# A change to a kernel

A Trainium2 kernel in raw Bass. Each change is traced through the code before it is run; then its result is given, and at the end why.

## The inputs

From the reference program:

~~~python
kernel_name = 'mk_xattn_ffn_d1_seqx_r4_0d354f'
~~~

The reference program's inputs, by name, type and shape:

~~~text
x: float32 [4, 512, 256]
ctx_1024: float32 [4, 512, 256]
mask_Bx1x1xS2_ff0: float32 [4, 1, 1, 512]
L0_xattn_W_Q: float32 [16, 256, 64]
L0_xattn_W_K: float32 [16, 256, 64]
L0_xattn_W_V: float32 [16, 256, 64]
L0_xattn_W_O: float32 [16, 64, 256]
L0_xattn_b_Q: float32 [16, 64]
L0_xattn_b_K: float32 [16, 64]
L0_xattn_b_V: float32 [16, 64]
L0_xattn_b_O: float32 [256]
L0_ffn_shared_w1: float32 [512, 256]
L0_ffn_shared_w2: float32 [256, 512]
L0_ffn_expert_w1: float32 [8, 512, 256]
L0_ffn_expert_w2: float32 [8, 256, 512]
L0_ffn_router_w: float32 [8, 256]
L0_ffn_ln_gamma: float32 [256]
L0_ffn_ln_beta: float32 [256]
~~~

## The kernel

This version passes the check below. Parts that the changes do not touch are left out, as marked.

~~~python
from contextlib import ExitStack
import concourse.bass as bass
from concourse import mybir
F32 = mybir.dt.float32
F32R = mybir.dt.float32r
U32 = mybir.dt.uint32
I32 = mybir.dt.int32
ALU = mybir.AluOpType
ACT = mybir.ActivationFunctionType
AX = mybir.AxisListType
P = 128
B, S, D = 4, 512, 256
T = B * S
NT = T // P
# ... lines 15 to 18 left out
QT = S // P
F = 512
FT = F // P
NE = 8
EPS = 1e-5
IGNORE = -1e5
SCALE = float(DH) ** -0.5
# ... lines 26 to 32 left out
T_W = [S - P * j for j in range(QT)]
# ... lines 34 to 39 left out
        def sb(name, shape, dt=F32):
            return ctx.enter_context(nc.sbuf_tensor(name, shape, dt))
# ... lines 42 to 46 left out
def attention_seen_keys(nc, x, ctx_t, mask, wkq, wv, bkq_d, ident_d, zt, xh, xl, lowest, future):
    ctx = ExitStack()
    with ctx:
        def sb(name, shape, dt=F32):
            return ctx.enter_context(nc.sbuf_tensor(name, shape, dt))
        def sem(name):
            return ctx.enter_context(nc.semaphore(name))
# ... lines 54 to 57 left out
        with nc.sbuf_tensor("cin", [P, 2, KT, S], F32) as cin:
            pass
        kqt = sb("kqt", [P, 2, 2, S], F32R)
        ident = sb("ident", [P, P])
        with nc.sbuf_tensor("maskb", [P, B, S], F32) as maskb:
            pass
        vt = sb("vt", [P, B, S])
# ... lines 65 to 76 left out
        kk = sb("kk", [P, 2, 2, 2, S], F32R)
        qq = sb("qq", [P, 2, 2, S], F32R)
# ... lines 79 to 85 left out
        zz = sb("zz", [P, 2, S])
# ... lines 87 to 91 left out
        s_const = sem("s_const")
        s_xin = [sem(f"s_xin{b}") for b in range(B)]
        s_mask, s_fut, s_low, s_tile = sem("s_mask"), sem("s_fut"), sem("s_low"), sem("s_tile")
        s_cin = [sem(f"s_cin{k}") for k in range(2)]
        s_gp, s_tab, passed = sem("s_gp"), sem("s_tab"), sem("passed")
        s_bn, s_agg, s_ve, s_rstd, s_xn = (sem(n) for n in ("s_bn", "s_agg", "s_ve", "s_rstd", "s_xn"))
        s_xt, s_xh, s_xl, s_chi, s_clo = (sem(n) for n in ("s_xt", "s_xh", "s_xl", "s_chi", "s_clo"))
        s_wkq, s_wv, s_skq, s_sv = (sem(n) for n in ("s_wkq", "s_wv", "s_skq", "s_sv"))
        s_proj, s_hi, s_lo = ([sem(f"{n}_{w}") for w in "kqv"] for n in ("s_proj", "s_hi", "s_lo"))
        s_vt = sem("s_vt")
        s_kd, s_qd = ([sem(f"{n}{k}") for k in range(2)] for n in ("s_kd", "s_qd"))
        S_TILES = {0: (0, 1), 2: (2,), 3: (3,)}
        S_PART = (0, 0, 2, 3)
        s_sc, s_max = ({i: sem(f"{n}{i}") for i in S_TILES} for n in ("s_sc", "s_max"))
        s_exp = sem("s_exp")
        s_t, s_ph, s_pl = ([sem(f"{n}{m}") for m in range(3)] for n in ("s_t", "s_ph", "s_pl"))
        s_nm, s_rc, s_nrm, s_z, s_zc, s_za = (sem(n) for n in ("s_nm", "s_rc", "s_nrm", "s_z", "s_zc", "s_za"))
        s_zo = [sem("s_zo0"), sem("s_zo1")]
# ... lines 110 to 149 left out
        def _(sp):
            sp.dma_start(ident[:], ident_d).then_inc(s_const, 16)
            sp.dma_start(bias[:], bkq_d).then_inc(s_const, 16)
            for b in range(B):
                if b < 2:
                    sp.dma_start(xin[:, b], x[b * S:(b + 1) * S, :].rearrange("(t p) d -> p t d", p=P)).then_inc(s_xin[b], 16)
                    sp.dma_start(cin[:, b], ctx_t[:, :, b * S:(b + 1) * S]).then_inc(s_cin[b], 16)
# ... lines 157 to 159 left out
            for b in range(2, B):
                sp.dma_start(xin[:, b], x[b * S:(b + 1) * S, :].rearrange("(t p) d -> p t d", p=P)).then_inc(s_xin[b], 16)
            sp.dma_start(maskb[:], mask.rearrange("b p n -> p b n")).then_inc(s_mask, 16)
            for b in range(2, B):
                sp.wait_ge(s_clo, b - 1)
                sp.dma_start(cin[:, b % 2], ctx_t[:, :, b * S:(b + 1) * S]).then_inc(s_cin[b % 2], 16)
# ... lines 166 to 180 left out
            def z_out(turn, u):
                b = u // 2
                sp.wait_ge(s_za, at(turn, s_za, 2 * u + 2))
                sp.dma_start(zt.rearrange("(a c) p t -> a c p t", c=2)[turn, u % 2, :, b * S:(b + 1) * S], zz[:, u % 2]).then_inc(s_zo[u % 2], 16)
# ... lines 185 to 198 left out
        def _(pool):
# ... lines 200 to 210 left out
            def context_low(b):
                pool.wait_ge(s_chi, b + 1)
                pool.tensor_tensor(cl[:, :, b * S:(b + 1) * S], cin[:, b % 2], ch[:, :, b * S:(b + 1) * S].bitcast(F32),
# ... lines 214 to 241 left out
            for i in range(QT):
                pool.wait_ge(s_tile, i + 1)
                dg = madd[:, :, S_OFF[i] + P * i:S_OFF[i] + P * (i + 1)]
                pool.tensor_tensor(dg, dg, ignore[:].rearrange("p (o n) -> p o n", o=1).to_broadcast([P, B, P]), ALU.add).then_inc(s_tab, 1)
# ... lines 246 to 274 left out
        def _(pe):
# ... lines 276 to 286 left out
            def project(turn, which, u):
# ... lines 288 to 299 left out
                if which == V_:
                    for m in range(2):
                        t = 2 * c + m
                        tokens = slice(b * S + t * P, b * S + (t + 1) * P)
# ... lines 304 to 307 left out
                else:
                    high_in, low_in = (ch, cl) if which == K_ else (xh, xl)
                    tokens = slice(b * S, (b + 1) * S)
# ... lines 311 to 347 left out
            def weighted(turn, u, s):
# ... lines 349 to 354 left out
                for g, (j, p_) in enumerate(terms):
                    last = pe.matmul(zps[:, j * P:S], vv[:, u // 2 % 2, j * 4 + n % 4, :], p_[:, n % 2, T_OFF[j]:T_OFF[j] + T_W[j]],
# ... lines 357 to 379 left out
        def _(act):
            def context_high(b):
                act.wait_ge(s_cin[b % 2], 16 * (b // 2 + 1))
                act.activation(ch[:, :, b * S:(b + 1) * S], cin[:, b % 2], ACT.Copy).then_inc(s_chi, 1)
            def x_high(b):
                act.wait_ge(s_xt, b + 1)
                act.activation(xh[:, :, b * S:(b + 1) * S], pps[:, :, :], ACT.Copy).then_inc(s_xh, 1)
# ... lines 387 to 454 left out
        def _(dve):
            def moments(b):
# ... lines 457 to 463 left out
                dve.tensor_scalar(var_eps[:, b % 2], mv[:, b % 2, :, 1], EPS, None, ALU.add).then_inc(s_ve, 1)
# ... lines 465 to 469 left out
            def x_low(b):
                dve.wait_ge(s_xh, b + 1)
                cols = slice(b * S, (b + 1) * S)
# ... lines 473 to 487 left out
            dve.tensor_scalar(future[:], tilemax[:], IGNORE, W8, ALU.add, ALU.mult).then_inc(s_fut, 1)
            dve.wait_ge(s_tab, B)
            def keys_low(turn, u):
                dve.wait_ge(s_hi[K_], at(turn, s_hi[K_], u + 1))
                dve.scalar_tensor_tensor(out=kqt[:, K_, 1], in0=pps[:, bank(K_, u), :], scalar=bias[:, 2 * turn + u // NU * 2 + u % 2, K_:K_ + 1],
                                         in1=kqt[:, K_, 0].bitcast(F32), op0=ALU.add, op1=ALU.subtract).then_inc(s_lo[K_], 1)
            def queries_low(turn, u):
                dve.wait_ge(s_hi[Q_], at(turn, s_hi[Q_], u + 1))
                dve.scalar_tensor_tensor(out=kqt[:, Q_, 1], in0=pps[:, bank(Q_, u), :], scalar=bias[:, 2 * turn + u // NU * 2 + u % 2, Q_:Q_ + 1],
                                         in1=kqt[:, Q_, 0].bitcast(F32), op0=ALU.add, op1=ALU.subtract).then_inc(s_lo[Q_], 1)
            def masked_max(turn, u, s, i):
# ... lines 499 to 504 left out
                last = dve.tensor_tensor_reduce(out=sc[:, n % NSB, S_OFF[i]:S_OFF[i] + S_W[i]],
                                         in0=sps[:, where, col:col + S_W[i]],
                                         in1=madd[:, b, S_OFF[i]:S_OFF[i] + S_W[i]],
                                         scale=1.0, scalar=-3.0e38, op0=ALU.add, op1=ALU.max,
# ... lines 509 to 529 left out
            def z_add(turn, u, s):
# ... lines 531 to 533 left out
                dve.tensor_tensor(zz[rows, u % 2, :], zps[DH:P, :], zz[rows, u % 2, :], ALU.add).then_inc(s_za, 1)
# ... lines 535 to 559 left out
def attention_all_keys(nc, ap, zt, xh, xl, lowest, future):
    ctx = ExitStack()
    with ctx:
        def sb(name, shape, dt=F32):
            return ctx.enter_context(nc.sbuf_tensor(name, shape, dt))
        def sem(name):
            return ctx.enter_context(nc.semaphore(name))
# ... lines 567 to 572 left out
        mask = sb("mask_a", [P, S])
        past, later = sb("past", [P, S]), sb("later", [P, S])
        w = sb("w_a", [P, 3, KT, P])
        c = sb("c_a", [P, KT, S])
        kqv = sb("kqv", [P, 3, S])
        v = sb("v_a", [P, QT, P])
        sc = sb("sc_a", [P, S])
        mx, nm, rs, rc = (sb(n, [P, 1]) for n in ("mx_a", "nm_a", "rs_a", "rc_a"))
        pt = sb("pt", [P, QT, P])
        zz = sb("zz_a", [P, S])
        pps = ctx.enter_context(nc.psum_tensor("pps_a", [P, 3, S], F32))
        vps = ctx.enter_context(nc.psum_tensor("vps_a", [P, QT, P], F32))
        sps = ctx.enter_context(nc.psum_tensor("sps_a", [P, S], F32))
# ... lines 586 to 588 left out
        a_in, a_gp, a_near, a_count, a_again, passed = (sem(n) for n in (
            "a_in", "a_gp", "a_near", "a_count", "a_again", "a_passed"))
        a_ld, a_kqv, a_copy, a_vt, a_sc, a_vec, a_nm, a_exp, a_p, a_pt, a_ptc, a_z, a_out = (sem(n) for n in (
# ... lines 592 to 596 left out
        def loops(eng, turn):
            eng.wait_ge(a_again, 1)
            n = eng.value_load(again[0:1, 0:1], min_val=0, max_val=1)
            with eng.If(n > 0):
                with eng.Fori(0, HP) as hp:
                    with eng.Fori(0, B) as b:
# ... lines 603 to 666 left out
        def _(dve):
            dve.memset(ones[:], 1.0).then_inc(a_near, 1)
            dve.scalar_tensor_tensor(out=near[:], in0=lowest[:], scalar=-W8 * FAR_BELOW, in1=future[:],
                                     op0=ALU.add, op1=ALU.is_lt).then_inc(a_near, 1)
            dve.wait_ge(a_near, 2)
            dve.tensor_reduce(nears[:], near[:].rearrange("p b i -> p (b i)"), AX.X, ALU.add).then_inc(a_near, 1)
# ... lines 673 to 678 left out
            def turn(hp, b, at):
                done = [0]
                def link(ins):
                    done[0] += 1
                    ins.then_inc(a_vec, 1)
                    dve.wait_ge(a_vec, at(a_vec, done[0]))
# ... lines 685 to 687 left out
                link(dve.tensor_scalar(later[:], mask[:], IGNORE, W8, ALU.add, ALU.mult))
                dve.wait_ge(a_kqv, at(a_kqv, 1))
                for which in (0, 1):
                    dve.tensor_scalar(kqv[:, which, :], pps[:, which, :], bias[:, bass.ds(hp, 1), which], None, ALU.add).then_inc(a_copy, 1)
# ... lines 692 to 694 left out
                for g, (s, i) in enumerate(UNITS):
                    diag = slice(i * P, (i + 1) * P)
                    dve.wait_ge(a_sc, at(a_sc, g + 1))
                    if i:
                        link(dve.tensor_tensor(sc[:, 0:i * P], sps[:, 0:i * P], past[:, 0:i * P], ALU.add))
                    link(dve.tensor_tensor(sc[:, diag], sps[:, diag], seen[:], ALU.mult))
                    link(dve.tensor_tensor(sc[:, diag], sc[:, diag], ignore[:], ALU.add))
                    link(dve.tensor_tensor(sc[:, diag], sc[:, diag], past[:, diag], ALU.add))
# ... lines 703 to 715 left out
NB = NT + NE - 1
NA = NT + NB
NS = NT // 2
def feed_forward(nc, ap, zt, rows_in, rows_out, out):
    with ExitStack() as ctx:
        def sb(name, shape, dt=F32):
            return ctx.enter_context(nc.sbuf_tensor(name, shape, dt))
        keep = {
            "x2": sb("x2", [P, NT, D]),
            "h": sb("h", [P, NT, D]),
            "slot": sb("slot", [P, NT], U32),
            "prob": sb("prob", [P, NT]),
            "expert": sb("expert", [P, NA], I32),
            "six": sb("six", [P, NA - 5], I32),
# ... lines 730 to 735 left out
        route(nc, ap, zt, rows_in, **keep)
        run_experts(nc, rows_in, rows_out, out, **keep)
def route(nc, ap, zt, rows_in, x2, h, slot, prob, expert, six, ident, t1, t2, s1, s2):
    ctx = ExitStack()
    with ctx:
        def sb(name, shape, dt=F32):
            return ctx.enter_context(nc.sbuf_tensor(name, shape, dt))
        def sem(name):
            return ctx.enter_context(nc.semaphore(name))
# ... lines 745 to 750 left out
        hs = sb("hs", [P, KT, S])
# ... lines 752 to 760 left out
        numbers = sb("numbers", [P, NA])
        before = sb("before", [P, P])
# ... lines 763 to 772 left out
        fslot = sb("fslot", [P, NT])
        ended = sb("ended", [P, NB, NE])
        ends_before = sb("ends_before", [P, NB])
        fexp = sb("fexp", [P, NA])
        two = sb("two", [P, NA - 1])
        rest = sb("rest", [P, NA - 5])
# ... lines 779 to 785 left out
        cps = last_ps[:, 256:512].rearrange("p (a t e) -> p a t e", a=2, t=NT)
        r_in, r_gp, r_x, r_bv, r_bo, passed, r_fill = (sem(n) for n in (
            "r_in", "r_gp", "r_x", "r_bv", "r_bo", "r_passed", "r_fill"))
        r_in2, r_x2 = sem("r_in2"), sem("r_x2")
        r_z = [sem("r_z0"), sem("r_z1")]
        r_w = [sem(f"r_w{k}") for k in range(3)]
        r_abs, r_add, r_sum, r_size, r_big, r_t, r_t2 = (sem(n) for n in (
            "r_abs", "r_add", "r_sum", "r_size", "r_big", "r_t", "r_t2"))
        r_o, r_res, r_dve, r_link, r_ve, r_pow, r_n2, r_hg, r_h, r_ht, r_hc, r_log, r_e, r_ez = (sem(n) for n in (
            "r_o", "r_res", "r_dve", "r_link", "r_ve", "r_pow", "r_n2", "r_hg", "r_h", "r_ht", "r_hc", "r_log", "r_e", "r_ez"))
        r_hot, r_cnt, r_tail, r_rows, r_hx = sem("r_hot"), sem("r_cnt"), sem("r_tail"), sem("r_rows"), sem("r_hx")
        NNORM, NSOFT = 2 * QT, 8
        C = {r_z[0]: 32, r_z[1]: 32, r_o: QT, r_res: QT, r_dve: NNORM, r_link: NSOFT, r_ve: 1, r_pow: 1, r_n2: 1, r_hg: 1,
             r_h: 1, r_ht: 1, r_hc: 1, r_hx: 1, r_log: 1, r_e: 1, r_ez: 1,
             r_abs: 3, r_add: 12, r_sum: 3, r_size: 6, r_big: 12, r_t: 3, r_t2: 3}
        WK = 3
        TURNS = (NE + 1) // WK
        assert TURNS * WK == NE + 1 and TURNS == B - 1
        W1 = KT * F
        def at(turn, s, k):
            return turn * C[s] + (C[s] + k)
        def bank(t):
            return t % NO
        def turns(eng, turn):
            with eng.Fori(0, TURNS - 1) as b:
                turn(b, True)
            turn(TURNS - 1, False)
        block = ctx.enter_context(nc.Block())
        @block.sync
        def _(sp):
            for d, s in ((wo, "wo"), (bv, "bv"), (rows, "rows")):
                sp.dma_start(d[:], ap[s]).then_inc(r_in, 16)
            def heads_out(b, tiles=range(QT)):
                zv = zt.rearrange("h p (b t q) -> b t p h q", b=B, q=P)
                for t in tiles:
                    sp.wait_ge(r_o, at(b, r_o, t - 1))
                    sp.dma_start(zs[:, t % 2], zv[b, t]).then_inc(r_z[t % 2], 16)
            def turn(b, more):
                heads_out(b + 1)
            xv = ap["x"].rearrange("(t p) d -> p t d", p=P)
            heads_out(0, (0, 1))
            sp.dma_start(x2[:, 0:QT], xv[:, 0:QT]).then_inc(r_x, 16)
            for d, s in ((ident, "ident"), (wr, "wr")):
                sp.dma_start(d[:], ap[s]).then_inc(r_in2, 16)
            heads_out(0, (2, 3))
            sp.dma_start(x2[:, QT:], xv[:, QT:]).then_inc(r_x2, 16)
            turns(sp, turn)
            sp.wait_ge(r_gp, 1)
            sp.dma_start(rows_in[NS * P:(NS + NB) * P].rearrange("(n p) d -> p n d", p=P),
                         zero[:].rearrange("p (o d) -> p o d", o=1).to_broadcast([P, NB, D])).then_inc(r_fill, 16)
            sp.wait_ge(r_fill, 16)
        @block.gpsimd
        def _(pool):
            for s, c in C.items():
                pool.sem_inc(s, c)
            pool.memset(zero[:], 0.0).then_inc(r_gp, 1)
            pool.memset(neg_half[:], -0.5).then_inc(r_gp, 1)
            pool.memset(ones[:], 1.0).then_inc(r_gp, 1)
            pool.memset(row0[:], 0.0).then_inc(r_gp, 1)
            pool.wait_ge(r_gp, 4)
            pool.memset(row0[0:1, :], 1.0).then_inc(r_gp, 1)
            pool.iota(numbers[:], pattern=[[1, NA]], base=0, channel_multiplier=0,
                      allow_small_or_imprecise_dtypes=True).then_inc(r_gp, 1)
            pool.affine_select(out=before[:], in_=ones[:], compare_op=ALU.is_gt, fill=0.0, base=0,
                               pattern=[[1, P]], channel_multiplier=-1).then_inc(r_gp, 1)
            pool.wait_ge(r_in, 48)
            def power(b):
                pool.wait_ge(r_ve, at(b, r_ve, 1))
                pool.tensor_tensor(rstd[:], ve[:], neg_half[:], ALU.pow).then_inc(r_pow, 1)
            def scale_shift(b):
                hb = h[:].rearrange("p (b t) d -> p b t d", b=B)[:, b]
                wait_alone(pool, r_n2, at(b, r_n2, 1), passed)
                pool.tensor_tensor(hb, hb, rows[:, 1:2, :].to_broadcast([P, QT, D]), ALU.mult).then_inc(r_hg, 1)
                pool.wait_ge(r_hx, at(b, r_hx, 0))
                wait_alone(pool, r_hg, at(b, r_hg, 1), passed)
                pool.tensor_tensor(hx[:], hb, rows[:, 2:3, :].to_broadcast([P, QT, D]), ALU.add).then_inc(r_h, 1)
            def size_sums(b, k):
                a1 = wa[:, 0:W1].rearrange("p (t n) -> p t n", t=KT)
                a2 = wa[:, W1:].rearrange("p (t n) -> p t n", t=FT)
                pool.wait_ge(r_sum, at(b, r_sum, k - 2))
                wait_alone(pool, r_abs, at(b, r_abs, k + 1), passed)
                pool.tensor_tensor(wsum[:, k, 0:F], a1[:, 0], a1[:, 1], ALU.add).then_inc(r_add, 1)
                pool.tensor_tensor(wsum[:, k, F:], a2[:, 0], a2[:, 1], ALU.add).then_inc(r_add, 1)
                for j in range(2, FT):
                    wait_alone(pool, r_add, at(b, r_add, 4 * k + j), passed)
                    pool.tensor_tensor(wsum[:, k, F:], wsum[:, k, F:], a2[:, j], ALU.add).then_inc(r_add, 1)
            def less(b, k):
                wait_alone(pool, r_big, at(b, r_big, 4 * k + 4), passed)
                e = bass.ds(b * WK + k, 1)
                pool.tensor_tensor(t2[:, e].rearrange("p o t n -> p (o t n)"), t2[:, e].bitcast(F32).rearrange("p o t n -> p (o t n)"),
                                   ww[:, k, W1:], ALU.subtract).then_inc(r_t2, 1)
            def load(b, k):
                wait_alone(pool, r_t, at(b, r_t, k - 2), passed)
                wait_alone(pool, r_t2, at(b, r_t2, k - 2), passed)
                pool.dma_start(ww[:, k], ap["w"][b * WK + k]).then_inc(r_w[k], 16)
            def turn(b, more):
                size_sums(b, 2)
# ... lines 883 to 917 left out
            def sizes(b, k):
                pe.wait_ge(r_size, at(b, r_size, 2 * k))
                pe.wait_ge(r_add, at(b, r_add, 4 * k + 4))
                pe.matmul(wps[:, 0, :], ones[:], wsum[:, k, 0:F], start=True, stop=True)
                pe.matmul(wps[:, 1, 0:D], ones[:], wsum[:, k, F:], start=True, stop=True).then_inc(r_sum, 1)
            def logits(b):
                pe.wait_ge(r_h, at(b, r_h, 1))
                pe.wait_ge(r_hc, at(b, r_hc, 0))
                for kt in range(KT):
                    for t in range(QT):
                        last = pe.transpose(hps[:, kt, t * P:(t + 1) * P], hx[:, t, kt * P:(kt + 1) * P], ident[:])
                last.then_inc(r_ht, 1)
                pe.wait_ge(r_hc, at(b, r_hc, 1))
                pe.wait_ge(r_e, at(b, r_e, 0))
                for t in range(QT):
                    for kt in range(KT):
                        last = pe.matmul(rps[:, t, :], hs[:, kt, t * P:(t + 1) * P], wr[:, kt, :], start=(kt == 0), stop=(kt == 1))
                last.then_inc(r_log, 1)
            def turn(b, more):
                sizes(b, 0)
                project(b + 1, (0,))
                sizes(b, 1)
                project(b + 1, (1, 2))
                sizes(b, 2)
                project(b + 1, (3,))
                logits(b)
            pe.wait_ge(r_gp, 5)
            project(0)
            pe.wait_ge(r_in2, 32)
            turns(pe, turn)
            logits(B - 1)
            pe.wait_ge(r_hot, B)
            pe.wait_ge(r_gp, 7)
            pe.matmul(cps[:, 0], before[:], hot[:], start=True, stop=True)
            pe.matmul(cps[:, 1], ones[:], hot[:], start=True, stop=True).then_inc(r_cnt, 1)
        @block.scalar
        def _(act):
            def sizes(b, k):
                act.wait_ge(r_w[k], b * 16 + 16)
                act.wait_ge(r_add, at(b, r_add, 4 * k))
                act.activation(wa[:], ww[:, k], ACT.Abs).then_inc(r_abs, 1)
            def router_in(b, loop_half=False):
                act.wait_ge(r_ht, at(b, r_ht, 1))
                act.wait_ge(r_log, at(b, r_log, 0))
                act.activation(hs[:], hps[:], ACT.Copy).then_inc(r_hc, 1)
                act.activation(h[:].rearrange("p (b t) d -> p b t d", b=B)[:, b], hx[:], ACT.Copy).then_inc(r_hx, 1)
                wait_alone(act, r_hx, at(b, r_hx, 1), passed)
                at_row = b * S if loop_half else (NB * P + b * S)
                act.dma_start(rows_in[bass.ds(at_row, S)].rearrange("(t p) d -> p t d", p=P),
                              h[:].rearrange("p (b t) d -> p b t d", b=B)[:, b]).then_inc(r_rows, 16)
            def router_exp(b):
                act.wait_ge(r_e, at(b, r_e, 1))
                act.activation(small[:, 1], small[:, 0], ACT.Exp).then_inc(r_ez, 1)
            def turn(b, more):
                sizes(b, 2)
                if more:
                    sizes(b + 1, 0)
                router_in(b, more)
                router_exp(b)
                if more:
                    sizes(b + 1, 1)
            sizes(0, 0)
            sizes(0, 1)
            turns(act, turn)
            router_in(B - 1)
            router_exp(B - 1)
            act.wait_ge(r_rows, 16 * B)
        @block.vector
        def _(dve):
            dve.wait_ge(r_in, 48)
            dve.tensor_copy(bvw, bv[:].rearrange("p (h o) -> p h o", o=1).to_broadcast([P, HP, P])).then_inc(r_bv, 1)
            dve.wait_ge(r_bo, 1)
            dve.tensor_tensor(rows[:, 0, :], rows[:, 0, :], wps[:, 1, 0:D], ALU.add).then_inc(r_bv, 1)
            def tile(v, b, t):
                return v[:, bass.ds(b * QT + t, 1), :].rearrange("p o d -> p (o d)")
            def residual(b, t):
                dve.wait_ge(r_o, at(b, r_o, t + 1))
                dve.tensor_tensor(tile(x2, b, t), ops[:, bank(t), 0:D], tile(x2, b, t), ALU.add).then_inc(r_res, 1)
            def norms(b):
                wait_alone(dve, r_res, at(b, r_res, QT), passed)
                for t in range(QT):
                    dve.bn_stats(stats[:, t, :], tile(x2, b, t)).then_inc(r_dve, 1)
                wait_alone(dve, r_dve, at(b, r_dve, QT), passed)
                for t in range(QT):
                    dve.bn_aggr(mv[:, t, :], stats[:, t, :]).then_inc(r_dve, 1)
                dve.wait_ge(r_dve, at(b, r_dve, 2 * QT))
                dve.tensor_scalar(ve[:], mv[:, :, 1], 1.0 + EPS, EPS * EPS, ALU.mult, ALU.add).then_inc(r_ve, 1)
                dve.wait_ge(r_pow, at(b, r_pow, 1))
                for t in range(QT):
                    last = dve.tensor_scalar(tile(h, b, t), tile(x2, b, t), mv[:, t, 0:1], rstd[:, t:t + 1], ALU.subtract, ALU.mult)
                last.then_inc(r_n2, 1)
            def weights(b, k):
                e = bass.ds(b * WK + k, 1)
                sc1, sc2 = s1[:, e, :].rearrange("p o n -> p (o n)"), s2[:, e, :].rearrange("p o n -> p (o n)")
                dve.wait_ge(r_sum, at(b, r_sum, k + 1))
# ... lines 1013 to 1024 left out
            def softmax(b):
                done = [0]
                def link(ins):
                    done[0] += 1
                    ins.then_inc(r_link, 1)
                    dve.wait_ge(r_link, at(b, r_link, done[0]))
# ... lines 1031 to 1040 left out
                link(dve.tensor_reduce(es, e, AX.X, ALU.add))
# ... lines 1042 to 1044 left out
                link(dve.scalar_tensor_tensor(out=cand, in0=below, scalar=float(NE), in1=iota, op0=ALU.mult, op1=ALU.add))
# ... lines 1046 to 1050 left out
                residual(b + 1, 0)
                weights(b, 1)
                residual(b + 1, 1)
                residual(b + 1, 2)
                weights(b, 2)
                residual(b + 1, 3)
                norms(b + 1)
                softmax(b)
            dve.wait_ge(r_x, 16)
            for t in range(QT):
                residual(0, t)
            norms(0)
            dve.wait_ge(r_x2, 16)
            turns(dve, turn)
            softmax(B - 1)
            dve.wait_ge(r_cnt, 1)
            done = [0]
            def link(ins):
                done[0] += 1
                ins.then_inc(r_tail, 1)
                dve.wait_ge(r_tail, done[0])
            rank, total = cps[:, 0], cps[:, 1]
            link(dve.tensor_copy(count[:, 0], total))
            src, dst = 0, 1
            for k in (1, 2, 4, 8):
                link(dve.tensor_copy(count[:, dst, 0:k], count[:, src, 0:k]))
                link(dve.tensor_tensor(count[:, dst, k:], count[:, src, k:], count[:, src, 0:NT - k], ALU.add))
                src, dst = dst, src
            counts = count[:, src, NT - 1, :]
            link(dve.scalar_tensor_tensor(out=filled[:], in0=numbers[:, 0:NT].rearrange("p (o n) -> p o n", o=1).to_broadcast([P, NE, NT]),
                                          scalar=float(P), in1=counts.rearrange("p (n o) -> p n o", o=1).to_broadcast([P, NE, NT]),
                                          op0=ALU.mult, op1=ALU.is_lt))
            link(dve.tensor_reduce(first[:], filled[:], AX.X, ALU.add))
            link(dve.tensor_copy(ends[:, 0], first[:]))
            a, z = 0, 1
            for k in (1, 2, 4):
                link(dve.tensor_copy(ends[:, z, 0:k], ends[:, a, 0:k]))
                link(dve.tensor_tensor(ends[:, z, k:], ends[:, a, k:], ends[:, a, 0:NE - k], ALU.add))
                a, z = z, a
            end = ends[:, a].rearrange("p (o n) -> p o n", o=1)
            link(dve.tensor_tensor(first[:], ends[:, a], first[:], ALU.subtract))
            link(dve.tensor_tensor(pos[:], count[:, src], total, ALU.subtract))
            link(dve.tensor_tensor(pos[:], pos[:], rank, ALU.add))
            link(dve.scalar_tensor_tensor(out=pos[:], in0=first[:].rearrange("p (o n) -> p o n", o=1).to_broadcast([P, NT, NE]),
                                          scalar=float(P), in1=pos[:], op0=ALU.mult, op1=ALU.add))
            link(dve.tensor_tensor(pos[:], pos[:], hot[:], ALU.mult))
            link(dve.tensor_reduce(fslot[:], pos[:], AX.X, ALU.add))
            link(dve.tensor_scalar(slot[:], fslot[:], float(NS * P), None, ALU.add))
            link(dve.tensor_tensor(ended[:], numbers[:, 0:NB].rearrange("p (n o) -> p n o", o=1).to_broadcast([P, NB, NE]),
                                   end.to_broadcast([P, NB, NE]), ALU.is_ge))
            link(dve.tensor_reduce(ends_before[:], ended[:], AX.X, ALU.add))
            link(dve.tensor_scalar(fexp[:], numbers[:], 0.0, None, ALU.mult))
            link(dve.tensor_scalar(fexp[:, NS:NS + NB], ends_before[:], 1.0, float(NE), ALU.add, ALU.min))
            link(dve.tensor_copy(expert[:], fexp[:]))
            link(dve.scalar_tensor_tensor(out=two[:], in0=fexp[:, 1:], scalar=16.0, in1=fexp[:, 0:NA - 1], op0=ALU.mult, op1=ALU.add))
            link(dve.scalar_tensor_tensor(out=rest[:], in0=two[:, 4:], scalar=256.0, in1=two[:, 2:NA - 3], op0=ALU.mult, op1=ALU.add))
            link(dve.scalar_tensor_tensor(out=six[:], in0=rest[:], scalar=256.0, in1=two[:, 0:NA - 5], op0=ALU.mult, op1=ALU.add))
            assert done[0] == TAIL, done[0]
TAIL = 33
def run_experts(nc, rows_in, rows_out, out, x2, h, slot, prob, expert, six, ident, t1, t2, s1, s2):
    ctx = ExitStack()
    with ctx:
        def sb(name, shape, dt=F32):
            return ctx.enter_context(nc.sbuf_tensor(name, shape, dt))
        def ps(name):
            return ctx.enter_context(nc.psum_tensor(name, [P, 2, 512], F32))
        def sem(name):
            return ctx.enter_context(nc.semaphore(name))
        hb = sb("hb", [P, 2, D])
        hh, hl = sb("hh", [P, 2, KT, P], F32R), sb("hl", [P, 2, KT, P], F32R)
        zf = sb("zf", [P, 2, F])
# ... lines 1122 to 1139 stand in the diff
            j, m = n
            if not isinstance(j, int) or UN * j + m >= 0:
                eng.wait_ge(s, j * UN + (m + 1))
        def after_dma(eng, s, n):
            j, m = n
            if not isinstance(j, int) or UN * j + m >= 0:
                eng.wait_ge(s[m % 2], j * (16 * UN // 2) + 16 * (m // 2 + 1))
        def there(n):
            j, m = n
            return not isinstance(j, int) or 0 <= UN * j + m < NA
        def number(n):
            return n[0] * UN + n[1]
        def schedule(eng, step, with_experts=False):
            def one(n):
                if not NS <= number(n) < NS + NB:
                    return 0
                return eng.value_load(expert[0:1, bass.ds(number(n), 1)], min_val=0, max_val=NE)
            def at(m):
                return (lambda k: (0, m + k),) + ((one,) if with_experts else ())
            for m in LEAD:
                step(*at(m))
            with eng.Fori(0, BODY) as j:
                found = ()
                if with_experts:
                    w = eng.value_load(six[0:1, bass.ds(j * UN + LEAD.stop - 1, 1)], min_val=0, max_val=NE * 0x111111)
                    found = (lambda n: ((w >> 4 * (n[1] - LEAD.stop + 1)) & 15).with_bounds(min_val=0, max_val=NE),)
                for m in range(LEAD.stop, LEAD.stop + UN):
                    step(lambda k, m=m: (j, m + k), *found)
            for m in REST:
                step(*at(m))
# ... lines 1170 to 1182 stand in the diff
                    if isinstance(n[0], int) and n[1] == NS:
                        sp.wait_ge(f_sct, 16 * NT)
                    after(sp, f_ht, i(2))
# ... lines 1186 to 1198 stand in the diff
                sp.dma_start(out.rearrange("(t p) d -> p t d", p=P)[:, t:t + 4], x2[:, t:t + 4, :]).then_inc(f_out, 16)
            sp.wait_ge(f_out, 16 * NT // 4)
        @block.gpsimd
# ... lines 1202 to 1209 stand in the diff
                pool.indirect_dma_start(yrt[:, t, :], None, rows_out[0:(NS + NB) * P], bass.IndirectOffsetOnAxis(ap=slot[:, t:t + 1], axis=0)).then_inc(f_rt[t // 4], 16)
        @block.tensor
        def _(pe):
            def step(i, block_expert):
                n = i(2)
                if there(n):
                    k = n[1] % 2
                    after_dma(pe, f_ld, n)
                    after(pe, f_hl, i(0))
                    for kt in range(KT):
                        last = pe.transpose(hps[:, k, kt * P:(kt + 1) * P], hb[:, k, kt * P:(kt + 1) * P], ident[:])
                    last.then_inc(f_ht, 1)
                n = i(1)
                if there(n):
                    k = n[1] % 2
                    e = block_expert(n)
                    after(pe, f_hl, n)
                    after(pe, f_z, i(-1))
                    parts = [(v, kt) for kt in range(KT) for v in (hh, hl)]
                    for v, kt in parts:
                        last = pe.matmul(fps[:, k, :], v[:, k, kt, :], t1[:, bass.ds(e, 1), kt, :].rearrange("p o n -> p (o n)"),
                                         start=((v, kt) == parts[0]), stop=((v, kt) == parts[-1]))
                    last.then_inc(f_f, 1)
                n = i(0)
                if there(n):
                    k = n[1] % 2
                    after(pe, f_silu, n)
                    after(pe, f_gl, i(-2))
                    for j in range(FT):
                        last = pe.transpose(gps[:, k, j * P:(j + 1) * P], gf[:, k, j * P:(j + 1) * P], ident[:])
                    last.then_inc(f_gt, 1)
                n = i(-1)
                if there(n):
                    k = n[1] % 2
                    e = block_expert(n)
                    after(pe, f_gl, n)
                    after(pe, f_yb, i(-3))
                    parts = [(v, j) for j in range(FT) for v in (gh, gl)]
                    for v, j in parts:
                        last = pe.matmul(yps[:, k, 0:D], v[:, k, j, :], t2[:, bass.ds(e, 1), j, :].rearrange("p o n -> p (o n)"),
                                         start=((v, j) == parts[0]), stop=((v, j) == parts[-1]))
                    last.then_inc(f_y, 1)
            schedule(pe, step, True)
        @block.scalar
        def _(act):
            def step(i):
                n = i(2)
                if there(n):
                    k = n[1] % 2
                    after(act, f_ht, n)
                    after(act, f_f, i(0))
                    act.activation(hh[:, k].rearrange("p t n -> p (t n)"), hps[:, k, 0:D], ACT.Copy).then_inc(f_hh, 1)
                n = i(0)
                if there(n):
                    k = n[1] % 2
                    after(act, f_gt, n)
                    after(act, f_y, i(-2))
                    act.activation(gh[:, k].rearrange("p t n -> p (t n)"), gps[:, k, :], ACT.Copy).then_inc(f_gh, 1)
                n = i(1)
                if there(n):
                    k = n[1] % 2
                    after(act, f_z, n)
                    after(act, f_gt, i(-1))
                    act.activation(gf[:, k], zf[:, k], ACT.Silu).then_inc(f_silu, 1)
            schedule(act, step)
        @block.vector
        def _(dve):
            def step(i, block_expert):
                n = i(2)
                if there(n):
                    k = n[1] % 2
                    after(dve, f_hh, n)
                    dve.tensor_tensor(hl[:, k].rearrange("p t n -> p (t n)"), hps[:, k, 0:D],
                                      hh[:, k].bitcast(F32).rearrange("p t n -> p (t n)"), ALU.subtract).then_inc(f_hl, 1)
                n = i(1)
                if there(n):
                    k = n[1] % 2
                    e = block_expert(n)
                    after(dve, f_f, n)
                    after(dve, f_silu, i(-1))
                    dve.tensor_tensor(zf[:, k], fps[:, k, :], s1[:, bass.ds(e, 1), :].rearrange("p o n -> p (o n)"), ALU.mult).then_inc(f_z, 1)
                n = i(0)
                if there(n):
                    k = n[1] % 2
                    after(dve, f_gh, n)
                    dve.tensor_tensor(gl[:, k].rearrange("p t n -> p (t n)"), gps[:, k, :],
                                      gh[:, k].bitcast(F32).rearrange("p t n -> p (t n)"), ALU.subtract).then_inc(f_gl, 1)
                n = i(-1)
                if there(n):
                    k = n[1] % 2
                    e = block_expert(n)
                    after(dve, f_y, n)
                    if isinstance(n[0], int) and n[1] >= NS + NB + 2:
                        dve.wait_ge(f_late, n[1] - NS - NB - 1)
                    else:
# ... lines 1305 to 1318 stand in the diff
                                         op0=ALU.mult, op1=ALU.add).then_inc(f_sum, 1)
            def step_and_sums(i, block_expert):
# ... lines 1321 to 1326 stand in the diff
                        for t in range(2 * (m - NA + 1), 2 * (m - NA + 2)):
                            add_routed(t)
            schedule(dve, step_and_sums, True)
            add_shared(NA - 1)
            for t in range(4, NT):
                add_routed(t)
def kernel(**inputs):
    import numpy as _np
    import concourse.bacc as _bacc
    from concourse import mybir as _mybir
    from concourse.bass_utils import run_bass_kernel_spmd as _run
    a = {k: _np.asarray(v) for k, v in inputs.items()}
    c = _np.ascontiguousarray
    wkqv = _np.stack([a[f"L0_xattn_W_{n}"] for n in "KQV"])
    wkqv = wkqv.reshape(3, HP, 2, KT, P, DH).transpose(1, 4, 0, 3, 2, 5)
    bkq = _np.stack([a[f"L0_xattn_b_{n}"] for n in "KQ"]).reshape(2, HP, P).transpose(2, 1, 0)
    ffn = "L0_ffn_"
    w1 = _np.concatenate([a[ffn + "shared_w1"][None], a[ffn + "expert_w1"]]).reshape(NE + 1, F, KT, P).transpose(0, 3, 2, 1)
    w2 = _np.concatenate([a[ffn + "shared_w2"][None], a[ffn + "expert_w2"]]).reshape(NE + 1, D, FT, P).transpose(0, 3, 2, 1)
    arrays = {
        "x": c(a["x"].reshape(T, D)),
        "ctx_t": c(a["ctx_1024"].reshape(T, KT, P).transpose(2, 1, 0)),
        "mask": c(_np.broadcast_to(a["mask_Bx1x1xS2_ff0"].reshape(B, 1, S), (B, P, S))),
        "wkqv": c(wkqv.reshape(HP, P, 3, KT, P)),
        "wkq": c(wkqv[:, :, 0:2].reshape(HQ, 2, P, 2, KT, P).transpose(0, 2, 1, 3, 4, 5)),
        "wv": c(wkqv[:, :, 2].reshape(HQ, 2, P, KT, P).transpose(0, 2, 3, 1, 4).reshape(HQ, P, KT, 2 * P)),
        "bkq": c(bkq),
        "bv": c(a["L0_xattn_b_V"].reshape(HP, P).T),
        "ident": _np.eye(P, dtype=_np.float32),
        "wo": c(a["L0_xattn_W_O"].reshape(HP, P, D).transpose(1, 0, 2)),
        "rows": c(_np.broadcast_to(_np.stack([a["L0_xattn_b_O"], a[ffn + "ln_gamma"], a[ffn + "ln_beta"]]), (P, 3, D))),
        "w": c(_np.concatenate([w1.reshape(NE + 1, P, KT * F), w2.reshape(NE + 1, P, FT * D)], axis=2)),
        "wr": c(a[ffn + "router_w"].reshape(NE, KT, P).transpose(2, 1, 0)),
    }
    nc = _bacc.Bacc("TRN2", target_bir_lowering=False, num_devices=1)
    ap = {n: nc.dram_tensor(f"in_{n}", v.shape, _mybir.dt.from_np(v.dtype), kind="ExternalInput").ap() for n, v in arrays.items()}
    out = nc.dram_tensor("out", (T, D), _mybir.dt.float32, kind="ExternalOutput").ap()
    zt = nc.dram_tensor("zt", (HP, P, T), _mybir.dt.float32, kind="Internal").ap()
    attention(nc, ap, zt)
    rows_in, rows_out = (nc.dram_tensor(n, (NA * P, D), _mybir.dt.float32, kind="Internal").ap() for n in ("rows_in", "rows_out"))
    feed_forward(nc, ap, zt, rows_in, rows_out, out)
    r = _run(nc, [{f"in_{n}": v for n, v in arrays.items()}], core_ids=[0])
    return _np.asarray(r.results[0]["out"]).reshape(B, S, D)
~~~

## The check

Each version is built for the chip and then run in the instruction-level simulator with its race detector on. The run must end, and the outputs must be finite and agree with the reference within bounds. A version can fail by a data race, a semaphore race, a deadlock, NaN or inf, wrong values, a read of memory that it has not written, or a refusal by the build. The simulator fills memory that was never written with NaN and refuses most reads of bytes that still belong to an earlier tile.

## Change 1, to the kernel above

~~~diff
--- before.py
+++ after.py
@@ -1122,18 +1122,17 @@
         gf = sb("gf", [P, 2, F])
         gh, gl = sb("gh", [P, 2, FT, P], F32R), sb("gl", [P, 2, FT, P], F32R)
         yb = sb("yb", [P, 2, D])
-        ysh = sb("ysh", [P, NS, D])
         yrt = sb("yrt", [P, NT, D])
         hps, fps, gps, yps = ps("hps3"), ps("fps"), ps("gps"), ps("yps")
         f_ld = [sem("f_ld0"), sem("f_ld1")]
         f_st = [sem("f_st0"), sem("f_st1")]
         f_ht, f_hh, f_hl, f_f, f_z, f_silu, f_gt, f_gh, f_gl, f_y, f_yb, passed = (sem(n) for n in (
             "f_ht", "f_hh", "f_hl", "f_f", "f_z", "f_silu", "f_gt", "f_gh", "f_gl", "f_y", "f_yb", "f_passed"))
-        f_sh, f_sct = sem("f_sh"), sem("f_sct")
+        f_sct = sem("f_sct")
         f_rt = [sem(f"f_rt{k}") for k in range(NT // 4)]
-        f_mid, f_late, f_sum, f_out = sem("f_mid"), sem("f_late"), sem("f_sum"), sem("f_out")
+        f_late, f_sum, f_out = sem("f_late"), sem("f_sum"), sem("f_out")
         UN = 4
-        LEAD = range(-4, NS - 3)
+        LEAD = range(-4, NS + 1)
         BODY = (NS + NB - 2 - LEAD.stop) // UN
         REST = range(LEAD.stop + UN * BODY, NA + 1)
         def after(eng, s, n):
@@ -1170,13 +1169,12 @@
         block = ctx.enter_context(nc.Block())
         @block.sync
         def _(sp):
-            sh = rows_out.rearrange("(t p) d -> p t d", p=P)
             def store(n):
                 after(sp, f_yb, n)
                 sp.dma_start(rows_out.rearrange("(n p) d -> n p d", p=P)[number(n)], yb[:, n[1] % 2]).then_inc(f_st[n[1] % 2], 16)
             def step(i):
                 n = i(-2)
-                if there(n) and not (isinstance(n[0], int) and n[1] >= NS + NB):
+                if there(n) and not (isinstance(n[0], int) and not NS <= n[1] < NS + NB):
                     store(n)
                 n = i(4)
                 if there(n):
@@ -1186,13 +1184,10 @@
                     sp.dma_start(hb[:, n[1] % 2], rows_in.rearrange("(n p) d -> n p d", p=P)[number(n)]).then_inc(f_ld[n[1] % 2], 16)
             for m in LEAD:
                 step(lambda k, m=m: (0, m + k))
-            with sp.Fori(0, BODY - 1) as j:
+            with sp.Fori(0, BODY) as j:
                 for m in range(LEAD.stop, LEAD.stop + UN):
                     step(lambda k, m=m: (j, m + k))
-            for n in (NS - 2, NS - 1):
-                sp.wait_ge(f_st[n % 2], 16 * (n // 2 + 1))
-            sp.dma_start(ysh[:], sh[:, 0:NS]).then_inc(f_sh, 16)
-            for m in range(LEAD.stop + UN * (BODY - 1), NA + 2):
+            for m in range(LEAD.stop + UN * BODY, NA + 2):
                 step(lambda k, m=m: (0, m + k))
             for t in range(0, NT, 4):
                 sp.wait_ge(f_sum, t + 4)
@@ -1202,8 +1197,6 @@
         def _(pool):
             for t in range(NT):
                 pool.indirect_dma_start(rows_in, bass.IndirectOffsetOnAxis(ap=slot[:, t:t + 1], axis=0), h[:, t, :], None).then_inc(f_sct, 16)
-            pool.wait_ge(f_sh, 16)
-            pool.tensor_tensor(x2[:, 0:NS], x2[:, 0:NS], ysh[:], ALU.add).then_inc(f_mid, 1)
             for n in (NS + NB - 2, NS + NB - 1):
                 pool.wait_ge(f_st[n % 2], 16 * (n // 2 + 1))
             for t in range(NT):
@@ -1305,14 +1298,19 @@
                         after_dma(dve, f_st, i(-3))
                     dve.tensor_tensor(yb[:, k], yps[:, k, 0:D], s2[:, bass.ds(e, 1), :].rearrange("p o n -> p (o n)"), ALU.mult).then_inc(f_yb, 1)
             def add_shared(n):
-                t = n - NB
+                t = n if n < NS else n - NB
                 dve.wait_ge(f_yb, n + 1)
-                dve.tensor_tensor(x2[:, t, :], x2[:, t, :], yb[:, n % 2], ALU.add).then_inc(f_late, 1)
+                added = dve.tensor_tensor(x2[:, t, :], x2[:, t, :], yb[:, n % 2], ALU.add)
+                if n < NS:
+                    added.then_inc(f_st[n % 2], 16)
+                else:
+                    added.then_inc(f_late, 1)
             def add_routed(t):
                 if t % 4 == 0:
                     dve.wait_ge(f_rt[t // 4], 64)
                 if t == 0:
-                    dve.wait_ge(f_mid, 1)
+                    for k in range(2):
+                        dve.wait_ge(f_st[k], 16 * NS // 2)
                 if t >= NS:
                     dve.wait_ge(f_late, t - NS + 1)
                 dve.scalar_tensor_tensor(out=x2[:, t, :], in0=yrt[:, t], scalar=prob[:, t:t + 1], in1=x2[:, t, :],
@@ -1321,6 +1319,8 @@
                 step(i, block_expert)
                 j, m = i(0)
                 if isinstance(j, int):
+                    if 0 <= m - 1 < NS:
+                        add_shared(m - 1)
                     if NS + NB <= m - 2 < NA:
                         add_shared(m - 2)
                     if m > NA - 2:
~~~

### Trace

1. The diff, in order.
 - `ysh`, `f_sh` and `f_mid` go, and `LEAD` becomes `range(-4, NS + 1)`.
 - SP: the view `sh` goes, and the store condition now also skips n < NS when the index is a Python integer. The loop runs `BODY` trips, the readback into `ysh` goes, and the tail starts at `LEAD.stop + UN * BODY`.
 - Pool: the wait on `f_sh` and the `x2[:, 0:NS]` add go.
 - DVE: `add_shared` accepts n < NS and increments `f_st[n % 2]` by 16. `add_routed(0)` waits for 64 on both `f_st`. `step_and_sums` calls `add_shared(m - 1)` for m from 1 to 8.

2. Constants: NT = 16, NE = 8, NB = 23, NS = 8, NA = 39.
 - Old `LEAD` was -4..4, its stop was 5, and BODY = (8+23-2-5)//4 = 6.
 - New `LEAD` is -4..8, its stop is 9, and BODY = (31-2-9)//4 = 5.
 - REST starts at 9+20 = 29 as before. SP's tail is 29..40. No step is lost or doubled by the ranges.

3. Does the packed expert word still line up? `six[0:1, bass.ds(j * UN + LEAD.stop - 1, 1)]` reads index 4j+8, at most 24, and `six` has NA-5 = 34 entries. For n = m-1 to m+1 the shift `n[1] - LEAD.stop + 1` runs 0..5, which is six nibbles starting at expert 4j+8. It matches the construction `two`, `rest`, `six`.

4. Is the scatter still awaited before block 8 loads? The load index is m+4, and it equals NS at m = 4, inside LEAD with an integer j. `sp.wait_ge(f_sct, 16 * NT)` is therefore emitted there.

5. Do the DVE adds for shared blocks run in order? At m = 1, the step writes `yb[:, 0]` for n = 0. Then `add_shared(0)` waits for `f_yb` 1 and increments `f_st[0]` to 16. At m = 3, n = 2 waits through `after_dma(dve, f_st, i(-3))` for block 0, which is 16, already issued. At m = 8, `add_shared(7)` should make `f_st[1]` 64, from blocks 1, 3, 5 and 7. All calls lie in LEAD (m up to 8), so none is missed and DVE does not wait on a later instruction of its own.

6. Intended totals: odd blocks are four adds plus stores 9, 11, ..., 29 (eleven), so 15*16 = 240. Pool's wait for n = 29 is 16*(14+1) = 240. Even blocks are four adds plus stores 8..30 (twelve), 256, and the wait for n = 30 is 256. The plan needs exactly one increment per block. Does SP store exactly 8..30?

7. SP by hand. The condition is `not (isinstance(n[0], int) and not NS <= n[1] < NS + NB)` with n = i(-2).
 - LEAD, m = -4..8: n[1] reaches 6, all integers below 8, so all are skipped.
 - Loop, first m = `LEAD.stop` = 9: n = (j, 7). Here j is the register of `Fori`, so `isinstance` is false and the condition is true. `there(n)` is true as well. `store(n)` is emitted with number 4j+7.
 - Trip j = 0 therefore stores block 7, trip j = 1 block 11, trip j = 4 blocks 23, 24, 25, 26. The tail at m = 29 stores 27, and so on to 30 at m = 32.
 SP stores 7..30, one block more than step 6 assumes.

8. What follows for `f_st[1]`. Block 7 increments it twice: DVE's `added.then_inc(f_st[n % 2], 16)` and the DMA in `store`, `.then_inc(f_st[n[1] % 2], 16)`. Each is released only by `f_yb` >= 8: `after(sp, f_yb, n)` at j = 0, m = 7 gives 8, and `dve.wait_ge(f_yb, n + 1)` gives 8. Nothing printed orders one against the other.

9. The first wait affected is DVE at j = 0, m = 10, with n = 9 and i(-3) = 7. It needs `f_st[1]` >= 0 + 16*(3+1) = 64. Before block 7 the count is 48. The missing 16 can come from the add or from the sixteen increments of the DMA. That is a wait that different increments can meet.

10. Memory behind that wait: DVE then writes `yb[:, 1]` for block 9, while the DMA of block 7 may still be reading `yb[:, 1]`. Its value 64 can be reached by the add alone, so the read of the DMA is not covered. The Trainium skill's DMA page says only the full count proves that a transfer has landed, and that two DMAs in flight sharing a semaphore can fill each other's count. This is a similar case, and it also permits a data race.

11. Later waits are one increment ahead. Block 11 waits for 80 before overwriting the bytes of store 9, yet 64 plus store 7 is already 80. Pool waits for 240, which is reached with store 27, so the gather can start before store 29 lands in `rows_out`. No deadlock arises, since the count only runs high.

12. The even side: blocks 0, 2, 4 and 6 are increments of DVE alone. Store 8 needs `f_yb` 9, and DVE writes block 8 only after `f_st[0]` >= 64. The adds and DMAs are ordered there.

13. Other places, briefly. The adds into `x2` are fp32 in SBUF on DVE, legal. `add_routed(0)` waits for 64 on both, late, after the waits for blocks 29 and 30. `rows_out` rows of blocks 0..6 are no longer written, but `slot` adds `NS * P` = 1024, so gathered rows start at block 8. A compute increment of 16 differs from the skill's usual 1; whether a builder refuses it the Trainium skill does not say. Space shrinks by `ysh`.

14. Weighing: the duplicate increment of block 7 is present on every schedule. The mixed wait for 64 on `f_st[1]` comes before the write of `yb[:, 1]` that would race with the store, so the semaphore race is met first, with the data race right behind it. The forecast is a failure by a semaphore race.

Verdict before the run: it fails with a semaphore race (chance of passing: 4 in 100).

### Result

The version failed with a data race.

~~~text
RaceCondition: Single-core race (core 0)
WRITE(yb) without proper synchronization with prior op READ(yb) that updates f_st1 to 80, but this WRITE only waited on f_st1 >= 64. The prior op is SDMA packets on HWDGE queue of SP (qSPDynamicHW) engines 0,1,2,3,4,5,6,7,8,9,10,11,12,13,14,15 (#346 on engine 0).
Prior Instruction I-9363 :  SP DMACopy out=[dt.float32@rows_out_set:R[SP_tmp_9361][[256, 128], [1, 256]], R64[SP_bcreg1_lo:SP_bcreg1_hi]] in=[dt.float32@yb_set+256:[[512, 128], [1, 256]], R64[SP_bcreg1_lo:SP_bcreg1_hi]] queue=qSPDynamicHW mode=Copy oob_is_err=True cce_op=AluOpType.bypass single_packet=False ant_dge_precooked=True  update:S[f_st1]+=16
Current Instruction I-10952 : DVE TensorTensor out=[dt.float32@yb_set+256:[[512, 128], [1, 256]]] in=[dt.float32@yps_set+512:[[1024, 128], [1, 256]], dt.float32@s2_set:R[DVE_tmp_10961][[2304, 128], [1, 256]]] op=AluOpType.mult  update:S[f_yb]++1
~~~

## Trying a fix

Steps 7 to 10 found this: READ(yb) is SP's extra store of block 7 (I-9363), raising `f_st1` to 80, while DVE's write for block 9 (I-10952) waits for 64. A repair must keep block 7 out of SP's register-indexed loop; shifting only SP's ranges leaves other engines' schedules alone.

~~~diff
--- before.py
+++ after.py
@@ -1183,10 +1183,10 @@
                     after(sp, f_ht, i(2))
                     sp.dma_start(hb[:, n[1] % 2], rows_in.rearrange("(n p) d -> n p d", p=P)[number(n)]).then_inc(f_ld[n[1] % 2], 16)
-            for m in LEAD:
+            for m in range(LEAD.start, LEAD.stop + 1):
                 step(lambda k, m=m: (0, m + k))
             with sp.Fori(0, BODY) as j:
-                for m in range(LEAD.stop, LEAD.stop + UN):
+                for m in range(LEAD.stop + 1, LEAD.stop + 1 + UN):
                     step(lambda k, m=m: (j, m + k))
-            for m in range(LEAD.stop + UN * BODY, NA + 2):
+            for m in range(LEAD.stop + 1 + UN * BODY, NA + 2):
                 step(lambda k, m=m: (0, m + k))
             for t in range(0, NT, 4):
~~~

SP's step 9 now has an integer index, so block 7 is skipped. The loop stores 8 to 27, the tail 28 to 30, and the totals become 256 and 240. Loads still cover every block, the loop's last being 33, below NA. The risk left is a second fault behind the first, in the mixed use of `f_st` by DVE and DMA or in the unwritten shared rows of `rows_out`; the counts and indices speak against both. Chance of passing: 87 in 100.

The patched version passed the check.

The run confirms the counts and indices of the forecast in the simulator; the patched version was not run on a chip. The patch cures the fault and gives up nothing of the change. The cause's "A repair must keep block 7 out" is too strong: if `add_shared(7)` left `f_st[1]` alone and store 7 stayed, 64 would include that store. No run tested that.

## Why change 1 failed

The deciding rule is that a write over bytes that a DMA reads must be ordered after that read, here by a wait that cannot pass without that DMA's increment. It comes from the message, and the Trainium skill's DMA page supports it. Before the change only stores incremented `f_st`, once per block, so 64 on `f_st[1]` included store 7.

The extra store writes rows that no gather reads. The surplus 16, however, could let a chip return wrong rows through the overwrite of step 11, where block 11 replaces bytes that store 9 may still be reading (not run).

The trace in hindsight. Steps 7 to 10 reached the cause; step 14 ranked it wrongly. Step 9 called the 64 "a wait that different increments can meet" and step 14 put that first. Neither asked which increments DVE is sure to have behind it. The wait stands on DVE after `add_shared(1)`, `(3)`, `(5)` and `(7)` in its own program, and after its wait on `f_f` for block 11, which PE raises only behind a later `f_hl` increment of DVE, so those four are complete there and alone bring 64. No wait before block 9's write requires store 7, so the missing order holds on every schedule. Step 10 had this ("reached by the add alone") yet said only that it "permits" a data race.

Step 10 also left out that block 7's stored row is never gathered, though step 13 held the fact. The harm that reaches gathered rows is the overwrite in step 11, whose counts stand. Step 11 left out that Pool also waits for 256 on `f_st[0]`, which needs store 30. By the Trainium skill's DMA page, the semaphore write of store 30 on each DMA engine lands after that engine's earlier writes, and store 29 has the same shape and queue, so on a chip this second wait covers store 29. The shared count of step 9, met by two increments for block 7, is absent from the patched version: store 8 is the first issued, and store 9 needs `f_yb` 10, after DVE's wait for 64.

To carry over. When a build-time filter tests whether a loop index is a Python integer, work out the first trip of the register loop, where the filter does nothing. When a surplus increment is found, ask whether the waiting engine's own earlier increments, already known complete to it through an earlier wait, meet the wait; if so, the unawaited DMA read is a data race.
